# A change to a kernel

A Trainium2 kernel in raw Bass. Each change is traced through the code before it is run; then its result is given, and at the end why.

## The inputs

From the reference program:

~~~python
kernel_name = 'mk_audio_tower_d1_tok_audfeat512_r4_8c3b47'
~~~

The reference program's inputs, by name, type and shape:

~~~text
x: float32 [16, 64, 250]
L0_tok_conv_w: float32 [64, 1, 3]
L0_tok_conv_b: float32 [64]
L0_tok_lin_w: float32 [128, 64]
L0_tok_lin_b: float32 [128]
L0_tok_emb: float32 [64, 128]
L0_tok_ln_g: float32 [128]
L0_tok_ln_b: float32 [128]
L0_attn_kernel: float32 [3, 128, 128]
L0_ffn_W1: float32 [128, 128]
L0_ffn_b1: float32 [128]
L0_ffn_W2: float32 [128, 128]
L0_ffn_b2: float32 [128]
~~~

## The kernel

This version passes the check below.

~~~python
from contextlib import ExitStack
import concourse.bass as bass
from concourse import mybir
ALU = mybir.AluOpType
ACT = mybir.ActivationFunctionType
AX_X = mybir.AxisListType.X
F32 = mybir.dt.float32
BF16 = mybir.dt.bfloat16
EPS = 1e-5
SCORE_SCALE = 1.0 / 64 ** 0.5
def audio_tower(nc, x, tok_pack, weights, rows, out):
    NB, C, T = x.shape
    D = out.shape[2]
    H = T // 2
    NP = NB // 2
    DV = D + 1
    BIG = float(4 * T)
    x_pairs = x.rearrange("(k h) c t -> k (h c) t", h=2)
    out_pairs = out.rearrange("(j b) (a p) d -> j p (b a) d", b=2, p=H)
    with ExitStack() as ctx:
        def sb(name, shape, dt=F32):
            return ctx.enter_context(nc.sbuf_tensor(name, shape, dt))
        def sem(name):
            return ctx.enter_context(nc.semaphore(name))
        def bank(name):
            return ctx.enter_context(nc.psum_tensor(name, [128, 512], F32))
        bank_x = [bank("bank_x0"), bank("bank_x1")]
        bank_np, bank_v, bank_s0, bank_s1, bank_at, bank_o = (
            bank("bank_" + n) for n in ("np", "v", "s0", "s1", "at", "o"))
        x_ps = [t[0:H, 0:2 * D].rearrange("p (a d) -> p a d", a=2) for t in bank_x]
        n1t_ps = bank_np[:, 0:T]
        p_ps = bank_np[:, 0:T]
        v_ps = bank_v[0:H, 0:2 * D].rearrange("p (a d) -> p a d", a=2)
        s_ps = [t[0:H, 0:2 * T].rearrange("p (a t) -> p a t", a=2) for t in (bank_s0, bank_s1)]
        at_ps = bank_at[0:H, 0:2 * T].rearrange("p (c s) -> p c s", c=2)
        o_ps = bank_o[0:H, 0:2 * (D + 2)].rearrange("p (a d) -> p a d", a=2)
        sums_ps = bank_v[0:H, 0:T]
        t2_ps = [t[:, 0:2 * T] for t in bank_x]
        f1_ps = [bank_s0[:, 0:2 * T], bank_v[:, 0:2 * T]]
        y_ps = [t[0:H, :].rearrange("p (n d) -> p n d", d=D) for t in (bank_np, bank_at)]
        y_last_ps = bank_x[0][0:H, :].rearrange("p (n d) -> p n d", d=D)
        tok_w = sb("tok_w", [128, 2 * D + 4])
        lin_t = tok_w[:, 0:D]
        emb_b = tok_w[:, D + 4:2 * D + 4]
        conv_b = tok_w[:, D + 3:D + 4]
        lin_c = sb("lin_c", [128, D])
        lin_mean = sb("lin_mean", [128, 1])
        emb_mean = sb("emb_mean", [128, 1])
        emb_c = sb("emb_c", [128, D])
        mean_w = sb("mean_w", [128, H])
        cb_all = sb("cb_all", [H, D])
        cb_rest = sb("cb_rest", [C + 1, D])
        cb_rest2 = sb("cb_rest2", [C + 1, D])
        cb_hi = sb("cb_hi", [C + 1, D], BF16)
        cb_mid = sb("cb_mid", [C + 1, D], BF16)
        cb_rows = sb("cb_rows", [C + 1, D], BF16)
        warm = sb("warm", [128, 64], BF16)
        ones_b = sb("ones_b", [C + 1, H], BF16)
        w_sb = sb("w_sb", [128, 5 * D + 1])
        wq_t, wk_t, w_v, w1_t, w2_t = (w_sb[:, n * D:(n + 1) * D] for n in range(5))
        b1_col = w_sb[:, 5 * D:5 * D + 1]
        qk_w = sb("qk_w", [128, D])
        rows_sb = sb("rows_sb", [H, 3 * D])
        gamma = rows_sb[:, 0:D]
        beta_4, b2_4 = (rows_sb[:, n * D:(n + 1) * D].unsqueeze(1).broadcast_to((H, 4, D)) for n in (1, 2))
        ones_f = sb("ones_f", [H, H])
        ident = sb("ident", [128, 128])
        neg_half = sb("neg_half", [H, 4])
        eps = sb("eps", [H, 4])
        neg_one = sb("neg_one", [H, 4])
        one = sb("one", [H, 4])
        token_row = sb("token_row", [H, T])
        token_col = sb("token_col", [H, 2])
        x_head = sb("x_head", [128, 4, T + 2])
        x_slot = sb("x_slot", [128, T + 2])
        tap0 = sb("tap0", [128, T])
        tap01 = sb("tap01", [128, T])
        xc = sb("xc", [128, T])
        x_first = [sb(f"x_first{p}", [H, 2, D]) for p in range(2)]
        squared = sb("squared", [H, 4, D])
        var_x = sb("var_x", [H, 4])
        var_x_eps = sb("var_x_eps", [H, 4])
        rstd_x = sb("rstd_x", [H, 4])
        scaled = sb("scaled", [H, 4, D])
        h_all = sb("h_all", [H, NB, 2 * D])
        h_pairs = h_all[:, :, :].rearrange("p (k b) d -> p k (b d)", b=2)
        h_tiles = h_all[:, :, :].rearrange("p (k b) (a d) -> p k (b a) d", b=2, a=2)
        hb_all = sb("hb_all", [H, NP, 4, D])
        bn1 = sb("bn1", [H, 4, 6])
        mv1 = sb("mv1", [H, 4, 2])
        var1_eps = sb("var1_eps", [H, 4])
        neg_mean1 = sb("neg_mean1", [H, 4])
        rstd1 = sb("rstd1", [H, 4])
        shift1 = sb("shift1", [H, 4])
        n1 = [sb(f"n1_{p}", [H, 2, D]) for p in range(2)]
        n1t = [sb(f"n1t{p}", [128, T]) for p in range(2)]
        pt = [sb(f"pt{p}", [128, T]) for p in range(2)]
        v_sb = [sb(f"v{p}", [H, 2, DV]) for p in range(2)]
        neg_max = [sb(f"neg_max{p}", [H, 2]) for p in range(2)]
        a_sb = [sb(f"a{p}", [H, 2, T]) for p in range(2)]
        at_sb = [sb(f"at{p}", [H, 2, T]) for p in range(2)]
        row_sum = sb("row_sum", [H, 2])
        sum_diag = sb("sum_diag", [H, T])
        least = sb("least", [H, 1])
        cand0 = sb("cand0", [H, T])
        cand = sb("cand", [H, T])
        c0 = sb("c0", [H, 1])
        keep = sb("keep", [H, 2])
        rinv = sb("rinv", [H, 2])
        rinv_keep = sb("rinv_keep", [H, 2])
        bn2 = sb("bn2", [H, 4, 6])
        mv2 = sb("mv2", [H, 4, 2])
        var2_eps = sb("var2_eps", [H, 4])
        mean2 = sb("mean2", [H, NP, 4])
        rstd2 = sb("rstd2", [H, NP, 4])
        n2 = [sb(f"n2_{p}", [H, 4, D]) for p in range(2)]
        n2t = [sb(f"n2t{p}", [128, 2 * T]) for p in range(2)]
        g_sb = [sb(f"g{p}", [128, 2 * T]) for p in range(2)]
        landed_head = [sem(f"landed_x{k}") for k in range(4)]
        landed_x, landed_tok, landed_w, landed_rows, out_done = (
            sem(n) for n in ("landed_x", "landed_tok", "landed_w", "landed_rows", "out_done"))
        pads_zeroed, roots_consts, ident_zeroed, ident_ready, ones_ready, v_ones, iota_ready, tri_ready = (
            sem(n) for n in ("pads_zeroed", "roots_consts", "ident_zeroed", "ident_ready", "ones_ready",
                             "v_ones", "iota_ready", "tri_ready"))
        mean_w_ready, lin_centred, emb_centred, cb_mm, cb_ready, setup_step, qk_mm, qk_ready = (
            sem(n) for n in ("mean_w_ready", "lin_centred", "emb_centred", "cb_mm", "cb_ready", "setup_step",
                             "qk_mm", "qk_ready"))
        means_step, warm_ready, cb_all_ready, x_first_ready = (
            sem(n) for n in ("means_step", "warm_ready", "cb_all_ready", "x_first_ready"))
        tap0_ready, tap01_ready, conv_ready = (
            sem(n) for n in ("tap0_ready", "tap01_ready", "conv_ready"))
        xvar_ready, xvar_eps_ready, rstd_x_ready, x_scaled, h_ready = (
            sem(n) for n in ("xvar_ready", "xvar_eps_ready",
                             "rstd_x_ready", "x_scaled", "h_ready"))
        bn1_ready, stats1, eps1_ready, negm1_ready, rstd1_ready, shift1_ready, hb_ready = (
            sem(n) for n in ("bn1_ready", "stats1", "eps1_ready", "negm1_ready", "rstd1_ready",
                             "shift1_ready", "hb_ready"))
        stats2, eps2_ready, mean2_ready, rstd2_ready = (
            sem(n) for n in ("stats2", "eps2_ready", "mean2_ready", "rstd2_ready"))
        n2_ready, t2_mm, n2t_ready, f1_mm, gelu_ready, y_mm, y_ready = (
            sem(n) for n in ("n2_ready", "t2_mm", "n2t_ready", "f1_mm", "gelu_ready", "y_mm", "y_ready"))
        x_mm, n1_ready, n1t_mm, n1t_ready, p_mm, p_ready, v_mm, v_ready = (
            sem(n) for n in ("x_mm", "n1_ready", "n1t_mm", "n1t_ready", "p_mm", "p_ready", "v_mm", "v_ready"))
        s_mm, max_ready, exp_ready, at_mm, at_ready, o_mm, rinv_ready, keep_applied, resid_ready, bn2_ready = (
            sem(n) for n in ("s_mm", "max_ready", "exp_ready", "at_mm", "at_ready", "o_mm", "rinv_ready",
                             "keep_applied", "resid_ready", "bn2_ready"))
        sums_diagonal, sums_spread, sums_used, keep_ready = (
            sem(n) for n in ("sums_diagonal", "sums_spread", "sums_used", "keep_ready"))
        def after(value, first):
            return not isinstance(value, int) or value >= first
        block = ctx.enter_context(nc.Block())
        @block.sync
        def _(sp):
            sp.dma_start(x_head[:, 0, 1:T + 1], x_pairs[0]).then_inc(landed_head[0], 16)
            sp.dma_start(x_head[:, 1, 1:T + 1], x_pairs[1]).then_inc(landed_head[1], 16)
            sp.dma_start(w_sb[:, :], weights).then_inc(landed_w, 16)
            sp.dma_start(x_head[:, 2, 1:T + 1], x_pairs[2]).then_inc(landed_head[2], 16)
            sp.dma_start(x_head[:, 3, 1:T + 1], x_pairs[3]).then_inc(landed_head[3], 16)
            sp.dma_start(x_slot[:, 1:T + 1], x_pairs[4]).then_inc(landed_x, 16)
            with sp.Fori(5, NP) as k:
                sp.wait_ge(conv_ready, k)
                sp.dma_start(x_slot[:, 1:T + 1], x_pairs[k]).then_inc(landed_x, 16)
            with sp.Fori(0, NP - 1) as j:
                sp.wait_ge(y_ready, 2 * j + 2)
                sp.dma_start(out_pairs[j], hb_all[:, j, :, :]).then_inc(out_done, 16)
            for b in (NB - 2, NB - 1):
                sp.wait_ge(y_ready, b + 1)
                tiles = slice(2 * (b % 2), 2 * (b % 2) + 2)
                sp.dma_start(out_pairs[NP - 1][:, tiles, :], hb_all[:, NP - 1, tiles, :]).then_inc(out_done, 16)
            sp.wait_ge(out_done, 16 * (NP + 1))
        @block.gpsimd
        def _(pool):
            def first_tap(src):
                pool.tensor_scalar(tap0[:, :], src[:, 0:T], tok_w[:, D:D + 1], conv_b,
                                   ALU.mult, ALU.add).then_inc(tap0_ready, 1)
            def root_x(pair, par=0, m=2):
                tiles, done = slice(2 * par, 2 * par + 2 * m), 2 * pair + par + m
                pool.wait_ge(xvar_ready, 2 * done)
                pool.tensor_tensor(var_x_eps[:, tiles], var_x[:, tiles], eps[:, tiles], ALU.add)\
                    .then_inc(xvar_eps_ready, m)
                pool.wait_ge(xvar_eps_ready, done)
                pool.tensor_tensor(rstd_x[:, tiles], var_x_eps[:, tiles], neg_half[:, tiles], ALU.pow)\
                    .then_inc(rstd_x_ready, m)
            def root_1(pair, par=0, m=2):
                tiles, done = slice(2 * par, 2 * par + 2 * m), 2 * pair + par + m
                pool.wait_ge(stats1, done)
                pool.tensor_tensor(var1_eps[:, tiles], mv1[:, tiles, 1], eps[:, tiles], ALU.add).then_inc(eps1_ready, m)
                if after(pair, 1):
                    pool.tensor_tensor(neg_mean1[:, tiles], mv1[:, tiles, 0], neg_one[:, tiles], ALU.mult)\
                        .then_inc(negm1_ready, m)
                pool.wait_ge(eps1_ready, done)
                if after(done, 3):
                    pool.wait_ge(n1_ready, done - 2)
                pool.tensor_tensor(rstd1[:, tiles], var1_eps[:, tiles], neg_half[:, tiles], ALU.pow)\
                    .then_inc(rstd1_ready, m)
                if after(pair, 1):
                    pool.wait_ge(negm1_ready, done - 2)
                    pool.wait_ge(rstd1_ready, done)
                    pool.tensor_tensor(shift1[:, tiles], neg_mean1[:, tiles], rstd1[:, tiles], ALU.mult)\
                        .then_inc(shift1_ready, m)
            def root_2(k):
                pool.wait_ge(stats2, k + 1)
                pool.tensor_tensor(var2_eps[:, :], mv2[:, :, 1], eps[:, :], ALU.add).then_inc(eps2_ready, 1)
                pool.tensor_tensor(mean2[:, k, :], mv2[:, :, 0], one[:, :], ALU.mult).then_inc(mean2_ready, 1)
                pool.wait_ge(eps2_ready, k + 1)
                pool.tensor_tensor(rstd2[:, k, :], var2_eps[:, :], neg_half[:, :], ALU.pow).then_inc(rstd2_ready, 1)
            def add_beta(k):
                pool.wait_ge(x_scaled, 2 * k + 2)
                pool.tensor_tensor(h_tiles[:, k, :, :], scaled[:, :, :], beta_4, ALU.add).then_inc(h_ready, 2)
            def add_b2(k):
                pool.wait_ge(resid_ready, 2 * k + 2)
                pool.tensor_tensor(hb_all[:, k, :, :], h_tiles[:, k, :, :], b2_4, ALU.add).then_inc(hb_ready, 1)
            pool.memset(x_head[:, :, 0:1], 0.0).then_inc(pads_zeroed, 1)
            pool.memset(x_head[:, :, T + 1:T + 2], 0.0).then_inc(pads_zeroed, 1)
            pool.memset(x_slot[:, 0:1], 0.0).then_inc(pads_zeroed, 1)
            pool.memset(x_slot[:, T + 1:T + 2], 0.0).then_inc(pads_zeroed, 1)
            pool.memset(neg_half[:, :], -0.5).then_inc(roots_consts, 1)
            pool.memset(eps[:, :], EPS).then_inc(roots_consts, 1)
            pool.memset(neg_one[:, :], -1.0).then_inc(roots_consts, 1)
            pool.memset(one[:, :], 1.0).then_inc(roots_consts, 1)
            pool.memset(ident[:, :], 0.0).then_inc(ident_zeroed, 1)
            for p in range(2):
                pool.memset(v_sb[p][:, :, D:DV], 1.0).then_inc(v_ones, 1)
            pool.wait_ge(ident_zeroed, 1)
            pool.affine_select(out=ident[:, :], in_=ident[:, :], compare_op=ALU.not_equal, fill=1.0,
                               base=0, pattern=[[-1, 128]], channel_multiplier=1).then_inc(ident_ready, 1)
            pool.wait_ge(pads_zeroed, 4)
            pool.wait_ge(landed_tok, 16)
            pool.wait_ge(landed_head[0], 16)
            first_tap(x_head[:, 0, :])
            pool.iota(token_row[:, :], pattern=[[1, T]], base=0, channel_multiplier=0,
                      allow_small_or_imprecise_dtypes=True).then_inc(iota_ready, 1)
            pool.iota(token_col[:, :], pattern=[[H, 2]], base=0, channel_multiplier=1,
                      allow_small_or_imprecise_dtypes=True).then_inc(iota_ready, 1)
            pool.wait_ge(tap01_ready, 1)
            pool.wait_ge(landed_head[1], 16)
            first_tap(x_head[:, 1, :])
            pool.wait_ge(roots_consts, 4)
            root_x(0, 0, 1)
            root_x(0, 1, 1)
            root_1(0, 0, 1)
            root_x(1, 0, 1)
            root_1(0, 1, 1)
            pool.wait_ge(tap01_ready, 2)
            pool.wait_ge(landed_head[2], 16)
            first_tap(x_head[:, 2, :])
            root_x(1, 1, 1)
            root_1(1, 0, 1)
            pool.wait_ge(landed_head[3], 16)
            pool.wait_ge(tap01_ready, 3)
            first_tap(x_head[:, 3, :])
            root_1(1, 1, 1)
            root_x(2)
            pool.wait_ge(landed_rows, 16)
            add_beta(2)
            pool.wait_ge(landed_x, 16)
            pool.wait_ge(tap01_ready, 4)
            first_tap(x_slot)
            pool.wait_ge(landed_w, 16)
            for w in (w1_t, w2_t):
                pool.affine_select(out=w, in_=w, compare_op=ALU.is_ge, fill=0.0, base=0,
                                   pattern=[[1, D]], channel_multiplier=-1).then_inc(tri_ready, 1)
            with pool.Fori(1, NP - 4) as k:
                root_1(k + 1)
                root_x(k + 2)
                pool.wait_ge(landed_x, 16 * k + 16)
                pool.wait_ge(tap01_ready, k + 4)
                add_beta(k + 2)
                first_tap(x_slot)
                root_2(k - 1)
            for k in range(NP - 4, NP - 2):
                root_1(k + 1)
                root_x(k + 2)
                add_beta(k + 2)
                root_2(k - 1)
            root_1(NP - 1)
            root_2(NP - 3)
            add_b2(0)
            add_b2(1)
            root_2(NP - 2)
            add_b2(2)
            root_2(NP - 1)
            with pool.Fori(3, NP) as k:
                add_b2(k)
        @block.tensor
        def _(pe):
            def turn_n1(b, par):
                pe.wait_ge(n1_ready, b + 1)
                for a in range(2):
                    last = nc.tensor.transpose(n1t_ps[:, a * H:(a + 1) * H], n1[par][:, a, :], ident[0:H, 0:H])
                last.then_inc(n1t_mm, 1)
            def queries(b, par):
                pe.wait_ge(n1t_ready, b + 1)
                nc.tensor.matmul(p_ps, qk_w[:, :], n1t[par][:, :], start=True, stop=True).then_inc(p_mm, 1)
            def values(b, par):
                for a in range(2):
                    last = nc.tensor.matmul(v_ps[:, a, :], n1t[par][:, a * H:(a + 1) * H], w_v,
                                            start=True, stop=True)
                last.then_inc(v_mm, 1)
            def scores(b, par):
                pe.wait_ge(p_ready, b + 1)
                for a in range(2):
                    last = nc.tensor.matmul(s_ps[par][:, a, :], pt[par][:, a * H:(a + 1) * H], n1t[par][:, :],
                                            start=True, stop=True)
                last.then_inc(s_mm, 1)
            def turn_a(b, par):
                pe.wait_ge(exp_ready, b + 1)
                for a in range(2):
                    for c in range(2):
                        last = nc.tensor.transpose(at_ps[:, c, a * H:(a + 1) * H],
                                                   a_sb[par][:, a, c * H:(c + 1) * H], ident[0:H, 0:H])
                last.then_inc(at_mm, 1)
            def attend(b, par):
                pe.wait_ge(at_ready, b + 1)
                if after(b, 1):
                    pe.wait_ge(resid_ready, b)
                for a in range(2):
                    for c in range(2):
                        last = nc.tensor.matmul(o_ps[:, a, 0:DV], at_sb[par][:, c, a * H:(a + 1) * H],
                                                v_sb[par][:, c, :], start=(c == 0), stop=(c == 1))
                last.then_inc(o_mm, 1)
            def project(pair):
                pe.wait_ge(conv_ready, pair + 1)
                for a in range(2):
                    for par in range(2):
                        half = slice(par * C, (par + 1) * C)
                        nc.tensor.matmul(x_ps[par][:, a, :], xc[half, a * H:(a + 1) * H], lin_c[half, :],
                                         start=True, stop=False)
                    for par in range(2):
                        last = nc.tensor.matmul(x_ps[par][:, a, :], ones_b[:, 0:H], cb_rows[:, :],
                                                start=False, stop=True)
                        if a == 1:
                            last.then_inc(x_mm, 1)
            def keep_warm(count):
                for _ in range(count):
                    nc.tensor.matmul(bank_o[0:64, :], warm[:, :], warm[:, :].unsqueeze(1).broadcast_to((128, 8, 64)),
                                     start=True, stop=True)
            pe.wait_ge(warm_ready, 1)
            keep_warm(9)
            pe.wait_ge(ones_ready, 2)
            pe.wait_ge(mean_w_ready, 2)
            pe.wait_ge(emb_centred, 1)
            nc.tensor.matmul(bank_s0[0:H, 0:D], mean_w[:, :], emb_c[:, :], start=True, stop=True)\
                .then_inc(cb_mm, 1)
            keep_warm(1)
            pe.wait_ge(lin_centred, 1)
            pe.wait_ge(conv_ready, 1)
            for par in range(2):
                half = slice(par * C, (par + 1) * C)
                for a in range(2):
                    last = nc.tensor.matmul(x_ps[par][:, a, :], xc[half, a * H:(a + 1) * H], lin_c[half, :],
                                            start=True, stop=True)
                last.then_inc(x_mm, 1)
            pe.wait_ge(landed_w, 16)
            nc.tensor.matmul(bank_v[:, 0:D], wq_t, wk_t, start=True, stop=True).then_inc(qk_mm, 1)
            keep_warm(5)
            pe.wait_ge(cb_ready, 3)
            pe.wait_ge(x_first_ready, 2)
            project(1)
            keep_warm(9)
            pe.wait_ge(ident_ready, 1)
            turn_n1(0, 0)
            pe.wait_ge(qk_ready, 1)
            queries(0, 0)
            values(0, 0)
            scores(0, 0)
            turn_n1(1, 1)
            queries(1, 1)
            values(1, 1)
            pe.wait_ge(x_scaled, 4)
            project(2)
            turn_a(0, 0)
            scores(1, 1)
            turn_n1(2, 0)
            pe.wait_ge(v_ready, 2)
            pe.wait_ge(sums_diagonal, 1)
            nc.tensor.matmul(sums_ps, ones_f[:, :], sum_diag[:, :], start=True, stop=True).then_inc(sums_spread, 1)
            pe.wait_ge(v_ones, 2)
            attend(0, 0)
            pe.wait_ge(sums_used, 1)
            with pe.Fori(1, NP - 2) as k:
                queries(2 * k, 0)
                values(2 * k, 0)
                pe.wait_ge(x_scaled, 2 * k + 4)
                project(k + 2)
                turn_a(2 * k - 1, 1)
                scores(2 * k, 0)
                turn_n1(2 * k + 1, 1)
                attend(2 * k - 1, 1)
                queries(2 * k + 1, 1)
                values(2 * k + 1, 1)
                turn_a(2 * k, 0)
                scores(2 * k + 1, 1)
                turn_n1(2 * k + 2, 0)
                attend(2 * k, 0)
            for b in range(NB - 4, NB - 1):
                queries(b, b % 2)
                values(b, b % 2)
                turn_a(b - 1, 1 - b % 2)
                scores(b, b % 2)
                turn_n1(b + 1, 1 - b % 2)
                attend(b - 1, 1 - b % 2)
            def turn_n2(j, par):
                pe.wait_ge(n2_ready, j + 1)
                if after(j, 2):
                    pe.wait_ge(n2t_ready, j - 1)
                for n in range(4):
                    last = nc.tensor.transpose(t2_ps[par][:, n * H:(n + 1) * H], n2[par][:, n, :], ident[0:H, 0:H])
                last.then_inc(t2_mm, 1)
            def up(j, par):
                pe.wait_ge(n2t_ready, j + 1)
                if after(j, 2):
                    pe.wait_ge(gelu_ready, j - 1)
                nc.tensor.matmul(f1_ps[par], w1_t, n2t[par][:, :], start=True, stop=True).then_inc(f1_mm, 1)
            def down(j, par, banks=None):
                pe.wait_ge(gelu_ready, j + 1)
                if after(j, 2):
                    pe.wait_ge(y_ready, 2 * j - 2)
                for n in range(4):
                    bank = banks[n // 2] if banks else y_ps[par]
                    last = nc.tensor.matmul(bank[:, n, :], g_sb[par][:, n * H:(n + 1) * H], w2_t,
                                            start=True, stop=True)
                    if n % 2:
                        last.then_inc(y_mm, 1)
            queries(NB - 1, 1)
            values(NB - 1, 1)
            turn_n2(0, 0)
            turn_a(NB - 2, 0)
            scores(NB - 1, 1)
            turn_n2(1, 1)
            attend(NB - 2, 0)
            pe.wait_ge(tri_ready, 2)
            up(0, 0)
            turn_a(NB - 1, 1)
            up(1, 1)
            attend(NB - 1, 1)
            turn_n2(2, 0)
            down(0, 0)
            turn_n2(3, 1)
            up(2, 0)
            down(1, 1)
            with pe.Fori(1, NP // 2 - 1) as m:
                turn_n2(2 * m + 2, 0)
                up(2 * m + 1, 1)
                down(2 * m, 0)
                turn_n2(2 * m + 3, 1)
                up(2 * m + 2, 0)
                down(2 * m + 1, 1)
            up(NP - 1, 1)
            down(NP - 2, 0)
            down(NP - 1, 1, (y_ps[1], y_last_ps))
        @block.scalar
        def _(act):
            act.dma_start(tok_w[:, :], tok_pack).then_inc(landed_tok, 16)
            act.dma_start(rows_sb[:, :], rows.broadcast_to((H, 3 * D))).then_inc(landed_rows, 16)
            def squares(n, src=x_ps):
                nc.scalar.activation(squared[:, n, :], src[n // 2][:, n % 2, :], ACT.Square, scale=float(D) ** -0.5,
                                     accum_out=var_x[:, n:n + 1]).then_inc(xvar_ready, 1)
            def normalize_1(pair, par):
                act.wait_ge(shift1_ready, 2 * pair - 1 + par)
                for a in range(2):
                    n = 2 * par + a
                    last = nc.scalar.activation(n1[par][:, a, :], h_pairs[:, pair, n * D:(n + 1) * D], ACT.Identity,
                                                bias=shift1[:, n:n + 1], scale=rstd1[:, n:n + 1])
                last.then_inc(n1_ready, 1)
            def out_n1t(b, par):
                act.wait_ge(n1t_mm, b + 1)
                nc.scalar.activation(n1t[par][:, :], n1t_ps, ACT.Copy).then_inc(n1t_ready, 1)
            def out_p(b, par):
                act.wait_ge(p_mm, b + 1)
                nc.scalar.activation(pt[par][:, :], p_ps, ACT.Copy).then_inc(p_ready, 1)
            def out_v(b, par):
                act.wait_ge(v_mm, b + 1)
                nc.scalar.activation(v_sb[par][:, :, 0:D], v_ps, ACT.Copy).then_inc(v_ready, 1)
            def exps(b, par):
                act.wait_ge(max_ready, b + 1)
                for a in range(2):
                    last = nc.scalar.activation(a_sb[par][:, a, :], s_ps[par][:, a, :], ACT.Exp,
                                                bias=neg_max[par][:, a:a + 1])
                last.then_inc(exp_ready, 1)
            def out_at(b, par):
                act.wait_ge(at_mm, b + 1)
                nc.scalar.activation(at_sb[par][:, :, :], at_ps, ACT.Copy).then_inc(at_ready, 1)
            def step(k, xs=True):
                normalize_1(k, 1)
                out_p(2 * k, 0)
                out_v(2 * k, 0)
                if xs:
                    act.wait_ge(x_mm, 2 * k + 6)
                    squares(0)
                    squares(1)
                out_at(2 * k - 1, 1)
                if xs:
                    squares(2)
                    squares(3)
                out_n1t(2 * k + 1, 1)
                exps(2 * k, 0)
                out_p(2 * k + 1, 1)
                normalize_1(k + 1, 0)
                out_at(2 * k, 0)
                out_v(2 * k + 1, 1)
                out_n1t(2 * k + 2, 0)
                exps(2 * k + 1, 1)
            def head_squares(b, par):
                act.wait_ge(x_mm, b + 1)
                act.wait_ge(xvar_eps_ready, b - 1)
                squares(2 * par)
                squares(2 * par + 1)
            for n in range(4):
                act.wait_ge(x_first_ready, n // 2 + 1)
                squares(n, x_first)
            act.wait_ge(qk_mm, 1)
            nc.scalar.activation(qk_w[:, :], bank_v[:, 0:D], ACT.Copy, scale=SCORE_SCALE).then_inc(qk_ready, 1)
            head_squares(2, 0)
            head_squares(3, 1)
            out_n1t(0, 0)
            out_p(0, 0)
            out_v(0, 0)
            out_n1t(1, 1)
            out_p(1, 1)
            exps(0, 0)
            out_v(1, 1)
            normalize_1(1, 0)
            act.wait_ge(x_mm, 6)
            squares(0)
            squares(1)
            out_at(0, 0)
            squares(2)
            squares(3)
            out_n1t(2, 0)
            exps(1, 1)
            with act.Fori(1, NP - 2) as k:
                step(k)
            step(NP - 2, xs=False)
            def out_n2t(j, par):
                act.wait_ge(t2_mm, j + 1)
                if after(j, 2):
                    act.wait_ge(f1_mm, j - 1)
                nc.scalar.activation(n2t[par][:, :], t2_ps[par], ACT.Copy).then_inc(n2t_ready, 1)
            def gelu(j, par):
                act.wait_ge(f1_mm, j + 1)
                nc.scalar.activation(g_sb[par][:, :], f1_ps[par], ACT.Gelu, bias=b1_col).then_inc(gelu_ready, 1)
            normalize_1(NP - 1, 1)
            out_p(NB - 2, 0)
            out_v(NB - 2, 0)
            out_at(NB - 3, 1)
            out_n1t(NB - 1, 1)
            exps(NB - 2, 0)
            out_p(NB - 1, 1)
            out_v(NB - 1, 1)
            out_n2t(0, 0)
            out_at(NB - 2, 0)
            out_n2t(1, 1)
            exps(NB - 1, 1)
            out_at(NB - 1, 1)
            gelu(0, 0)
            with act.Fori(1, NP // 2) as m:
                for par in (1, 0):
                    out_n2t(2 * m + 1 - par, 1 - par)
                    gelu(2 * m - par, par)
            gelu(NP - 1, 1)
        @block.vector
        def _(dve):
            steps = [0]
            def chain(ins):
                steps[0] += 1
                ins.then_inc(setup_step, 1)
                dve.wait_ge(setup_step, steps[0])
            def second_tap(k, src):
                if isinstance(k, int) and k >= 1:
                    dve.wait_ge(conv_ready, k)
                dve.wait_ge(tap0_ready, k + 1)
                nc.vector.scalar_tensor_tensor(tap01[:, :], src[:, 1:T + 1], tok_w[:, D + 1:D + 2], tap0[:, :],
                                               ALU.mult, ALU.add).then_inc(tap01_ready, 1)
            def third_tap(k, src):
                dve.wait_ge(tap01_ready, k + 1)
                if after(k, 1):
                    dve.wait_ge(x_mm, 2 * k)
                nc.vector.scalar_tensor_tensor(xc[:, :], src[:, 2:T + 2], tok_w[:, D + 2:D + 3], tap01[:, :],
                                               ALU.mult, ALU.add).then_inc(conv_ready, 1)
            def scale_x(pair, par=0, m=2, src=x_ps):
                done = 2 * pair + par + m
                dve.wait_ge(rstd_x_ready, done)
                for n in range(2 * par, 2 * par + 2 * m):
                    last = nc.vector.scalar_tensor_tensor(scaled[:, n, :], src[n // 2][:, n % 2, :], rstd_x[:, n:n + 1],
                                                          gamma, ALU.mult, ALU.mult)
                last.then_inc(x_scaled, m)
            def stats_1(pair, par=0, m=2):
                dve.wait_ge(h_ready, 2 * pair + par + m)
                for n in range(2 * par, 2 * par + 2 * m):
                    last = nc.vector.bn_stats(bn1[:, n, :], h_pairs[:, pair, n * D:(n + 1) * D])
                last.then_inc(bn1_ready, m)
            def aggregate_1(par=0, m=2):
                for n in range(2 * par, 2 * par + 2 * m):
                    last = nc.vector.bn_aggr(mv1[:, n, :], bn1[:, n, :])
                last.then_inc(stats1, m)
            def head_h(pair, par, src):
                scale_x(pair, par, 1, src)
                dve.wait_ge(x_scaled, 2 * pair + par + 1)
                nc.vector.tensor_tensor(h_tiles[:, pair, 2 * par:2 * par + 2, :], scaled[:, 2 * par:2 * par + 2, :],
                                        beta_4[:, 0:2, :], ALU.add).then_inc(h_ready, 1)
            def head_stats(pair, par):
                b = 2 * pair + par
                stats_1(pair, par, 1)
                dve.wait_ge(bn1_ready, b + 1)
                if b >= 2:
                    dve.wait_ge(rstd1_ready, b - 1)
                    dve.wait_ge(n1_ready, b - 1)
                aggregate_1(par, 1)
            def head_n1(par):
                dve.wait_ge(rstd1_ready, par + 1)
                for n in (2 * par, 2 * par + 1):
                    last = nc.vector.tensor_scalar(n1[par][:, n % 2, :], h_tiles[:, 0, n, :], mv1[:, n, 0:1],
                                                   rstd1[:, n:n + 1], ALU.subtract, ALU.mult)
                last.then_inc(n1_ready, 1)
            def row_max(b, par):
                dve.wait_ge(s_mm, b + 1)
                nc.vector.tensor_reduce(neg_max[par][:, :], s_ps[par], AX_X, ALU.max, negate=True).then_inc(max_ready, 1)
            def residual(b):
                dve.wait_ge(o_mm, b + 1)
                nc.vector.reciprocal(rinv[:, :], o_ps[:, :, D]).then_inc(rinv_ready, 1)
                dve.wait_ge(rinv_ready, b + 1)
                nc.vector.tensor_tensor(rinv_keep[:, :], rinv[:, :], keep[:, :], ALU.mult).then_inc(keep_applied, 1)
                dve.wait_ge(keep_applied, b + 1)
                for a in range(2):
                    h = h_all[:, b, a * D:(a + 1) * D]
                    last = nc.vector.scalar_tensor_tensor(h, o_ps[:, a, 0:D], rinv_keep[:, a:a + 1], h,
                                                          ALU.mult, ALU.add)
                last.then_inc(resid_ready, 1)
            def stats_2(k, par):
                dve.wait_ge(resid_ready, 2 * k + 1 + par)
                for n in (2 * par, 2 * par + 1):
                    last = nc.vector.bn_stats(bn2[:, n, :], h_pairs[:, k, n * D:(n + 1) * D])
                last.then_inc(bn2_ready, 1)
            def aggregate_2():
                for n in range(4):
                    last = nc.vector.bn_aggr(mv2[:, n, :], bn2[:, n, :])
                last.then_inc(stats2, 1)
            nc.vector.memset(warm[:, :], 1.0).then_inc(warm_ready, 1)
            nc.vector.memset(mean_w[0:C, :], 1.0 / C).then_inc(mean_w_ready, 1)
            nc.vector.memset(mean_w[C:, :], 1.0).then_inc(mean_w_ready, 1)
            nc.vector.memset(ones_b[:, :], 1.0).then_inc(ones_ready, 1)
            nc.vector.memset(ones_f[:, :], 1.0).then_inc(ones_ready, 1)
            chain(nc.vector.memset(cb_rows[:, :], 0.0))
            dve.wait_ge(landed_tok, 16)
            nc.vector.tensor_reduce(lin_mean[:, :], lin_t, AX_X, ALU.add).then_inc(means_step, 1)
            nc.vector.tensor_reduce(emb_mean[:, :], emb_b, AX_X, ALU.add).then_inc(means_step, 1)
            dve.wait_ge(means_step, 2)
            nc.vector.tensor_scalar(lin_mean[:, :], lin_mean[:, :], 1.0 / D, None, ALU.mult).then_inc(means_step, 1)
            nc.vector.tensor_scalar(emb_mean[:, :], emb_mean[:, :], 1.0 / D, None, ALU.mult).then_inc(means_step, 1)
            dve.wait_ge(means_step, 4)
            nc.vector.tensor_scalar(emb_c[:, :], emb_b, emb_mean[:, :], None, ALU.subtract)\
                .then_inc(emb_centred, 1)
            second_tap(0, x_head[:, 0, :])
            nc.vector.tensor_scalar(lin_c[:, :], lin_t, lin_mean[:, :], None, ALU.subtract).then_inc(lin_centred, 1)
            third_tap(0, x_head[:, 0, :])
            dve.wait_ge(cb_mm, 1)
            cb_ps = bank_s0[0:C + 1, 0:D]
            nc.vector.tensor_copy(cb_all[:, :], bank_s0[0:H, 0:D]).then_inc(cb_all_ready, 1)
            chain(nc.vector.tensor_copy(cb_hi[:, :], cb_ps))
            chain(nc.vector.tensor_tensor(cb_rest[:, :], cb_ps, cb_hi[:, :], ALU.subtract))
            dve.wait_ge(cb_all_ready, 1)
            for par in range(2):
                dve.wait_ge(x_mm, par + 1)
                nc.vector.tensor_tensor(x_first[par][:, :, :], x_ps[par], cb_all[:, :].unsqueeze(1).broadcast_to((H, 2, D)),
                                        ALU.add).then_inc(x_first_ready, 1)
            chain(nc.vector.tensor_copy(cb_mid[:, :], cb_rest[:, :]))
            chain(nc.vector.tensor_tensor(cb_rest2[:, :], cb_rest[:, :], cb_mid[:, :], ALU.subtract))
            nc.vector.tensor_copy(cb_rows[0:1, :], cb_hi[0:1, :]).then_inc(cb_ready, 1)
            nc.vector.tensor_copy(cb_rows[32:33, :], cb_mid[32:33, :]).then_inc(cb_ready, 1)
            nc.vector.tensor_copy(cb_rows[64:65, :], cb_rest2[64:65, :]).then_inc(cb_ready, 1)
            second_tap(1, x_head[:, 1, :])
            third_tap(1, x_head[:, 1, :])
            dve.wait_ge(landed_rows, 16)
            head_h(0, 0, x_first)
            head_stats(0, 0)
            head_h(0, 1, x_first)
            head_n1(0)
            head_stats(0, 1)
            head_h(1, 0, x_ps)
            head_n1(1)
            head_stats(1, 0)
            second_tap(2, x_head[:, 2, :])
            row_max(0, 0)
            third_tap(2, x_head[:, 2, :])
            head_h(1, 1, x_ps)
            head_stats(1, 1)
            second_tap(3, x_head[:, 3, :])
            dve.wait_ge(exp_ready, 1)
            chain(nc.vector.tensor_reduce(row_sum[:, :], s_ps[0], AX_X, ALU.add))
            for a in range(2):
                last = nc.vector.tensor_scalar(sum_diag[:, a * H:(a + 1) * H], ident[0:H, 0:H], row_sum[:, a:a + 1],
                                               None, ALU.mult)
            last.then_inc(sums_diagonal, 1)
            row_max(1, 1)
            dve.wait_ge(sums_spread, 1)
            chain(nc.vector.tensor_reduce(least[:, :], sums_ps, AX_X, ALU.min))
            nc.vector.tensor_scalar(cand0[:, :], sums_ps, least[:, :], BIG, ALU.is_gt, ALU.mult).then_inc(sums_used, 1)
            third_tap(3, x_head[:, 3, :])
            scale_x(2)
            dve.wait_ge(sums_used, 1)
            dve.wait_ge(iota_ready, 2)
            chain(nc.vector.tensor_tensor(cand[:, :], cand0[:, :], token_row[:, :], ALU.add))
            chain(nc.vector.tensor_reduce(c0[:, :], cand[:, :], AX_X, ALU.min))
            nc.vector.tensor_scalar(keep[:, :], token_col[:, :], c0[:, :], None, ALU.not_equal).then_inc(keep_ready, 1)
            def from_scores(k):
                stats_2(k - 1, 0)
                residual(2 * k - 1)
                stats_2(k - 1, 1)
                scale_x(k + 2)
                dve.wait_ge(bn2_ready, 2 * k)
                row_max(2 * k + 1, 1)
                aggregate_2()
            dve.wait_ge(keep_ready, 1)
            residual(0)
            stats_1(2)
            dve.wait_ge(bn1_ready, 6)
            dve.wait_ge(shift1_ready, 2)
            aggregate_1()
            row_max(2, 0)
            second_tap(4, x_slot)
            third_tap(4, x_slot)
            from_scores(1)
            with dve.Fori(2, NP - 3) as k:
                residual(2 * k - 2)
                stats_1(k + 1)
                dve.wait_ge(bn1_ready, 2 * k + 4)
                second_tap(k + 3, x_slot)
                aggregate_1()
                third_tap(k + 3, x_slot)
                row_max(2 * k, 0)
                from_scores(k)
            def finish(j, y, first=0, m=2):
                tiles = slice(2 * first, 2 * first + 2 * m)
                dve.wait_ge(hb_ready, j + 1)
                dve.wait_ge(y_mm, 2 * j + first + m)
                nc.vector.tensor_tensor(hb_all[:, j, tiles, :], y[:, tiles, :], hb_all[:, j, tiles, :],
                                        ALU.add).then_inc(y_ready, m)
            def normalize_2(j, par):
                dve.wait_ge(mean2_ready, j + 1)
                dve.wait_ge(rstd2_ready, j + 1)
                if after(j, 2):
                    dve.wait_ge(t2_mm, j - 1)
                for n in range(4):
                    last = nc.vector.tensor_scalar(n2[par][:, n, :], h_pairs[:, j, n * D:(n + 1) * D],
                                                   mean2[:, j, n:n + 1], rstd2[:, j, n:n + 1],
                                                   ALU.subtract, ALU.mult)
                last.then_inc(n2_ready, 1)
            for k in range(NP - 3, NP):
                residual(2 * k - 2)
                if k < NP - 1:
                    stats_1(k + 1)
                    dve.wait_ge(bn1_ready, 2 * k + 4)
                    aggregate_1()
                else:
                    normalize_2(1, 1)
                row_max(2 * k, 0)
                stats_2(k - 1, 0)
                residual(2 * k - 1)
                if k < NP - 2:
                    scale_x(k + 2)
                elif k < NP - 1:
                    normalize_2(0, 0)
                row_max(2 * k + 1, 1)
                stats_2(k - 1, 1)
                dve.wait_ge(bn2_ready, 2 * k)
                dve.wait_ge(rstd2_ready, k - 1)
                aggregate_2()
            residual(NB - 2)
            stats_2(NP - 1, 0)
            normalize_2(2, 0)
            normalize_2(3, 1)
            residual(NB - 1)
            stats_2(NP - 1, 1)
            dve.wait_ge(bn2_ready, NB)
            dve.wait_ge(rstd2_ready, NP - 1)
            aggregate_2()
            for j in range(4, NP):
                normalize_2(j, j % 2)
                finish(j - 4, y_ps[j % 2])
            for j in range(NP - 4, NP - 1):
                finish(j, y_ps[j % 2])
            finish(NP - 1, y_ps[1], 0, 1)
            finish(NP - 1, y_last_ps, 1, 1)
def kernel(x, L0_tok_conv_w, L0_tok_conv_b, L0_tok_lin_w, L0_tok_lin_b, L0_tok_emb, L0_tok_ln_g, L0_tok_ln_b,
           L0_attn_kernel, L0_ffn_W1, L0_ffn_b1, L0_ffn_W2, L0_ffn_b2):
    import numpy as np
    import concourse.bacc as bacc
    from concourse.bass_utils import run_bass_kernel_spmd
    tok = np.concatenate([L0_tok_lin_w.T, L0_tok_conv_w[:, 0, :], L0_tok_conv_b[:, None]], axis=1)
    emb = np.concatenate([L0_tok_emb, L0_tok_lin_b[None, :],
                          np.zeros((2 * tok.shape[0] - L0_tok_emb.shape[0] - 1, L0_tok_emb.shape[1]), L0_tok_emb.dtype)])
    arrays = {
        "x_dram": np.ascontiguousarray(x),
        "tok_dram": np.ascontiguousarray(np.concatenate([np.concatenate([tok, tok], axis=0), emb], axis=1)),
        "weights_dram": np.ascontiguousarray(np.concatenate(
            [L0_attn_kernel[0].T, L0_attn_kernel[1].T, L0_attn_kernel[2], L0_ffn_W1.T, L0_ffn_W2.T,
             L0_ffn_b1[:, None]], axis=1)),
        "rows_dram": np.ascontiguousarray(np.concatenate([L0_tok_ln_g, L0_tok_ln_b, L0_ffn_b2])[None, :]),
    }
    nc = bacc.Bacc("TRN2", target_bir_lowering=False, num_devices=1)
    args = [nc.dram_tensor(n, a.shape, mybir.dt.from_np(a.dtype), kind="ExternalInput").ap()
            for n, a in arrays.items()]
    out_shape = (x.shape[0], x.shape[2], L0_tok_lin_w.shape[0])
    args.append(nc.dram_tensor("out_dram", out_shape, F32, kind="ExternalOutput").ap())
    audio_tower(nc, *args)
    r = run_bass_kernel_spmd(nc, [arrays], core_ids=[0])
    return r.results[0]["out_dram"]
~~~

## The check

Each version is built for the chip and then run in the instruction-level simulator with its race detector on. The run must end, and the outputs must be finite and agree with the reference within bounds. A version can fail by a data race, a semaphore race, a deadlock, NaN or inf, wrong values, a read of memory that it has not written, or a refusal by the build. The simulator fills memory that was never written with NaN and refuses most reads of bytes that still belong to an earlier tile. The race detector takes semaphore waits and drains, with what follows from them, as order. Queue order serves between TensorE's matmuls and transposes, except in the row-tile case below; on another engine it does not order a compute instruction's write after an earlier compute instruction's read, whatever the distance. It also counts as data races, when nothing orders them, two engines on one PSUM bank and 32-partition quadrant, reads included; two matmuls from different row tiles of one tiling mode into one bank and quadrant; and two Pool instructions in which different Q7 cores both read or both write the same 16 partitions, the cores being counted from each operand's start partition. A wait on an engine's compute instruction covers its earlier compute instructions. Most reads of SBUF or PSUM bytes last written under another tensor's name are refused, padding included.

## Change 1, to the kernel above

~~~diff
--- before.py
+++ after.py
@@ -14,7 +14,6 @@
     H = T // 2
     NP = NB // 2
     DV = D + 1
-    BIG = float(4 * T)
     x_pairs = x.rearrange("(k h) c t -> k (h c) t", h=2)
     out_pairs = out.rearrange("(j b) (a p) d -> j p (b a) d", b=2, p=H)
     with ExitStack() as ctx:
@@ -63,7 +62,6 @@
         rows_sb = sb("rows_sb", [H, 3 * D])
         gamma = rows_sb[:, 0:D]
         beta_4, b2_4 = (rows_sb[:, n * D:(n + 1) * D].unsqueeze(1).broadcast_to((H, 4, D)) for n in (1, 2))
-        ones_f = sb("ones_f", [H, H])
         ident = sb("ident", [128, 128])
         neg_half = sb("neg_half", [H, 4])
         eps = sb("eps", [H, 4])
@@ -99,10 +97,8 @@
         neg_max = [sb(f"neg_max{p}", [H, 2]) for p in range(2)]
         a_sb = [sb(f"a{p}", [H, 2, T]) for p in range(2)]
         at_sb = [sb(f"at{p}", [H, 2, T]) for p in range(2)]
-        row_sum = sb("row_sum", [H, 2])
-        sum_diag = sb("sum_diag", [H, T])
+        key_sum = sb("key_sum", [128, 1])
         least = sb("least", [H, 1])
-        cand0 = sb("cand0", [H, T])
         cand = sb("cand", [H, T])
         c0 = sb("c0", [H, 1])
         keep = sb("keep", [H, 2])
@@ -144,8 +140,8 @@
         s_mm, max_ready, exp_ready, at_mm, at_ready, o_mm, rinv_ready, keep_applied, resid_ready, bn2_ready = (
             sem(n) for n in ("s_mm", "max_ready", "exp_ready", "at_mm", "at_ready", "o_mm", "rinv_ready",
                              "keep_applied", "resid_ready", "bn2_ready"))
-        sums_diagonal, sums_spread, sums_used, keep_ready = (
-            sem(n) for n in ("sums_diagonal", "sums_spread", "sums_used", "keep_ready"))
+        key_sum_ready, sums_spread, sums_used, keep_ready = (
+            sem(n) for n in ("key_sum_ready", "sums_spread", "sums_used", "keep_ready"))
         def after(value, first):
             return not isinstance(value, int) or value >= first
         block = ctx.enter_context(nc.Block())
@@ -228,9 +224,9 @@
             pool.wait_ge(landed_tok, 16)
             pool.wait_ge(landed_head[0], 16)
             first_tap(x_head[:, 0, :])
-            pool.iota(token_row[:, :], pattern=[[1, T]], base=0, channel_multiplier=0,
+            pool.iota(token_row[:, :], pattern=[[-1, T]], base=T, channel_multiplier=0,
                       allow_small_or_imprecise_dtypes=True).then_inc(iota_ready, 1)
-            pool.iota(token_col[:, :], pattern=[[H, 2]], base=0, channel_multiplier=1,
+            pool.iota(token_col[:, :], pattern=[[-H, 2]], base=T, channel_multiplier=-1,
                       allow_small_or_imprecise_dtypes=True).then_inc(iota_ready, 1)
             pool.wait_ge(tap01_ready, 1)
             pool.wait_ge(landed_head[1], 16)
@@ -337,7 +333,7 @@
                                      start=True, stop=True)
             pe.wait_ge(warm_ready, 1)
             keep_warm(9)
-            pe.wait_ge(ones_ready, 2)
+            pe.wait_ge(ones_ready, 1)
             pe.wait_ge(mean_w_ready, 2)
             pe.wait_ge(emb_centred, 1)
             nc.tensor.matmul(bank_s0[0:H, 0:D], mean_w[:, :], emb_c[:, :], start=True, stop=True)\
@@ -373,8 +369,8 @@
             scores(1, 1)
             turn_n1(2, 0)
             pe.wait_ge(v_ready, 2)
-            pe.wait_ge(sums_diagonal, 1)
-            nc.tensor.matmul(sums_ps, ones_f[:, :], sum_diag[:, :], start=True, stop=True).then_inc(sums_spread, 1)
+            pe.wait_ge(key_sum_ready, 1)
+            nc.tensor.matmul(sums_ps, key_sum[:, :].broadcast_to((128, H)), pt[0][:, :], start=True, stop=True).then_inc(sums_spread, 1)
             pe.wait_ge(v_ones, 2)
             attend(0, 0)
             pe.wait_ge(sums_used, 1)
@@ -640,7 +636,6 @@
             nc.vector.memset(mean_w[0:C, :], 1.0 / C).then_inc(mean_w_ready, 1)
             nc.vector.memset(mean_w[C:, :], 1.0).then_inc(mean_w_ready, 1)
             nc.vector.memset(ones_b[:, :], 1.0).then_inc(ones_ready, 1)
-            nc.vector.memset(ones_f[:, :], 1.0).then_inc(ones_ready, 1)
             chain(nc.vector.memset(cb_rows[:, :], 0.0))
             dve.wait_ge(landed_tok, 16)
             nc.vector.tensor_reduce(lin_mean[:, :], lin_t, AX_X, ALU.add).then_inc(means_step, 1)
@@ -686,22 +681,17 @@
             head_h(1, 1, x_ps)
             head_stats(1, 1)
             second_tap(3, x_head[:, 3, :])
-            dve.wait_ge(exp_ready, 1)
-            chain(nc.vector.tensor_reduce(row_sum[:, :], s_ps[0], AX_X, ALU.add))
-            for a in range(2):
-                last = nc.vector.tensor_scalar(sum_diag[:, a * H:(a + 1) * H], ident[0:H, 0:H], row_sum[:, a:a + 1],
-                                               None, ALU.mult)
-            last.then_inc(sums_diagonal, 1)
+            nc.vector.tensor_reduce(key_sum[:, :], n1t[0][:, :], AX_X, ALU.add).then_inc(key_sum_ready, 1)
             row_max(1, 1)
             dve.wait_ge(sums_spread, 1)
             chain(nc.vector.tensor_reduce(least[:, :], sums_ps, AX_X, ALU.min))
-            nc.vector.tensor_scalar(cand0[:, :], sums_ps, least[:, :], BIG, ALU.is_gt, ALU.mult).then_inc(sums_used, 1)
+            dve.wait_ge(iota_ready, 2)
+            nc.vector.scalar_tensor_tensor(cand[:, :], sums_ps, least[:, :], token_row[:, :],
+                                           ALU.is_le, ALU.mult).then_inc(sums_used, 1)
             third_tap(3, x_head[:, 3, :])
             scale_x(2)
             dve.wait_ge(sums_used, 1)
-            dve.wait_ge(iota_ready, 2)
-            chain(nc.vector.tensor_tensor(cand[:, :], cand0[:, :], token_row[:, :], ALU.add))
-            chain(nc.vector.tensor_reduce(c0[:, :], cand[:, :], AX_X, ALU.min))
+            chain(nc.vector.tensor_reduce(c0[:, :], cand[:, :], AX_X, ALU.max))
             nc.vector.tensor_scalar(keep[:, :], token_col[:, :], c0[:, :], None, ALU.not_equal).then_inc(keep_ready, 1)
             def from_scores(k):
                 stats_2(k - 1, 0)
~~~

### Trace

**Step 1, the diff by hunk.**
- `BIG`, `ones_f`, `row_sum`, `sum_diag` and `cand0` go. `key_sum` [128, 1] arrives.
- Semaphore `sums_diagonal` is replaced by `key_sum_ready`.
- `token_row` becomes T - t. `token_col` becomes T - (aH + p).
- PE's wait on `ones_ready` falls from 2 to 1, and the memset of `ones_f` goes.
- The `sums_ps` matmul (bank_v) now takes broadcast `key_sum` as stationary and `pt[0]` as moving.
- DVE loses `dve.wait_ge(exp_ready, 1)`, the reduce of `s_ps[0]` and the two diagonal products. It gains a reduce of `n1t[0]` into `key_sum`.
- `cand` is made by one `scalar_tensor_tensor` (`is_le`, `mult`) from `sums_ps`, `least` and `token_row`. `c0` becomes a max, and the wait on `iota_ready` moves earlier.

**Step 2, shapes and algebra.** `cb_ps = bank_s0[0:C + 1, ...]` and the 128-row tiles fit C = 64, D = 128, H = 128, T = 256. A score is s[q, t] = sum over d of pt[d, q] * n1t[d, t]. Its row sum is the sum over d of pt[d, q] * key_sum[d]. The new matmul gives out[i, q] = that sum on all H partitions. The scale already sits in `qk_w`, so the values match the old ones up to fp32 rounding.

**Step 3, selection.** The old code took the smallest t whose sum is not above `least`. The new `cand` is T - t there and 0 elsewhere. Its max is T minus the first such t, at least 1. `token_col` equals T - token, so `not_equal` gives 0 for exactly that token. The result is the same, ties included.

**Step 4, counts.** `ones_ready` has one increment left, from `ones_b`, and PE waits for 1. `key_sum_ready` gets 1 and PE waits for 1. `iota_ready` gets 2 before Pool's later work, and DVE waits for 2. `sums_used` is incremented once, by the instruction that makes `cand`, and waited on before the `c0` reduce. `chain` counts through `steps`, so fewer calls cause no mismatch.

**Step 5, operand legality.** `cand` has one PSUM tensor (`sums_ps`) and one SBUF tensor (`token_row`), starting at partition 0. The Trainium skill's PSUM page allows at most one PSUM tensor input, which is met. The stationary operand has 128 partitions from dim 0 and step 0 over H columns. `pt[0]` is [128, 256] fp32, and its output of 256 columns fits one bank.

**Step 6, is `n1t[0]` written before the new reduce?** ACT writes it in `out_n1t(0, 0)` and raises `n1t_ready` to 1. PE's `queries(0, 0)` waits for that, and `scores(0, 0)` raises `s_mm` to 1 later on PE. DVE's `row_max(0, 0)` waited for `s_mm` 1 earlier in its stream. The read after write is ordered.

**Step 7, who overwrites `n1t[0]` next?** ACT does, in `out_n1t(2, 0)`: `act.wait_ge(n1t_mm, b + 1)`, so `n1t_mm` >= 3. Is the DVE reduce finished by then? `n1t_mm` 3 comes from `turn_n1(2, 0)` on PE. The printed PE order is:
- `pe.wait_ge(x_scaled, 4)`, `project(2)`, `turn_a(0, 0)`, `scores(1, 1)`, `turn_n1(2, 0)`;
- only then `pe.wait_ge(v_ready, 2)` and `pe.wait_ge(key_sum_ready, 1)`.

So the wait on `key_sum_ready` stands after the transpose whose increment releases ACT's write.

**Step 8, does an indirect chain close it?** Each wait before that write goes back to DVE work as follows.
- `x_scaled` 4 comes from `head_h(1, 1, x_ps)`, ahead of the reduce.
- `project(2)` needs `conv_ready` 3, from `third_tap(2, ...)`, also ahead.
- `turn_a(0, 0)` needs `exp_ready` 1, which needs `max_ready` 1 from `row_max(0, 0)`, ahead.
- `scores(1, 1)` needs `p_ready` 2, from ACT behind PE, whose `turn_n1(1, 1)` needs `n1_ready` 2 from `head_n1(1)`, ahead.
- `turn_n1(2, 0)` needs `n1_ready` 3, from `normalize_1(1, 0)`. That needs `shift1_ready` 1, from Pool's `root_1(1, 0, 1)`, which needs `stats1` 3 from `head_stats(1, 0)`, ahead.
- Pool's earlier `root_x(1, 1, 1)` needs `xvar_ready` 8 from ACT, and `first_tap` of slice 2 needs `tap01_ready` 2, ahead.
- ACT itself waits for `x_mm` 6 and `at_mm` 1, covered by the same PE items. `exps(1, 1)`, which needs `max_ready` 2 from after the reduce, is issued after `out_n1t(2, 0)`.

No wait on this path is met by the reduce or by anything later on DVE. DVE's read of `n1t[0]` and ACT's write of it are unordered: a write after read across engines, on all 128 partitions.

**Step 9, did the old code have it?** It read `s_ps[0]`, whose next writer is `scores(2, 0)` on PE, after the `sums_diagonal` wait. That was ordered. The new source has an earlier overwriter, which the handshake does not cover.

**Step 10, the other accesses.** `pt[0]` is rewritten by `out_p(2, 0)` after `p_mm` 3, and `queries(2, 0)` follows the sums matmul on PE, whose matmuls complete in order. That read is safe. Bank_v is overwritten by that matmul only after `v_ready` 2, and `values(2, 0)` comes after `sums_used` 1, which covers both DVE reads of `sums_ps`. The removed `exp_ready` wait guarded the `s_ps[0]` read against ACT's read of the same bank. That DVE read is gone, so the wait's removal leaves bank_s0 clean.

**Step 11, weighing.** Values, counts and operands hold up. The unordered pair on `n1t[0]` is in straight-line code and does not depend on data. Even if DVE happens to read early, the race detector would find no wait between the two. The forecast is a data race between the `key_sum` reduce and `out_n1t(2, 0)`.

Verdict before the run: it fails with a data race (chance of passing: 4 in 100).

### Result

The version failed with a data race.

~~~text
RaceCondition: Single-core race (core 0)
WRITE(n1t0) without proper synchronization with prior op READ(n1t0) which is DVE instruction #62, but this WRITE is only synchronized with DVE instructions through #55.
Prior Instruction I-1050 : DVE TensorReduce out=[dt.float32@key_sum_set:[[1, 128], [1, 1]]] in=[dt.float32@n1t0_set:[[250, 128], [1, 250]]] op=AluOpType.add axis=AxisListType.X  update:S[key_sum_ready]++1
Current Instruction I-767 : ACT Activation wait:S[n1t_mm]>=3 out=[dt.float32@n1t0_set:[[250, 128], [1, 250]]] in=[dt.float32@bank_np_set:[[512, 128], [1, 250]], 0, 1, 0] func=ActivationFunctionType.Copy  update:S[n1t_ready]++1
~~~

## Trying a fix

Steps 7 and 8 found this fault. The message's I-1050 is the `key_sum` reduce, DVE #62; I-767, waiting for `n1t_mm` >= 3, is `out_n1t(2, 0)`. Its known DVE order ends at #55. ACT needs `key_sum_ready` 1 before that write.

~~~diff
--- before.py
+++ after.py
@@ -524,4 +524,5 @@
             squares(2)
             squares(3)
+            act.wait_ge(key_sum_ready, 1)
             out_n1t(2, 0)
             exps(1, 1)
~~~

The new wait places the overwrite of `n1t[0]` after the DVE reduce. It should not deadlock: the reduce and the DVE work ahead of it need only ACT work before `out_n1t(2, 0)`. The semaphore has one increment, and two waits for it are harmless. The lost `exp_ready` wait and `chain` calls are covered by `sums_spread`, the `least` chain and the wait for `sums_used`. A hidden race or a changed choice of token remains a small risk. Chance of passing: 91 in 100.

The patched version passed the check.

The run confirms that the race on `n1t[0]` is gone and that the counts and waits complete in the simulator; the patched version was not run on a chip. The patch cures the fault. It gives up the freedom of ACT to run `out_n1t(2, 0)` ahead of the reduce. Moving PE's `pe.wait_ge(key_sum_ready, 1)` before `turn_n1(2, 0)` would mend it too, but was not run.

## Why change 1 failed

The check's rule decides the case: a write after a read on another engine needs a semaphore wait, or what follows from one, that covers the read. Before the change DVE made no read of `n1t[0]`, so `n1t_mm` >= 3 was enough for its overwrite. The old source `s_ps[0]` was protected by PE's wait on `sums_diagonal` ahead of `scores(2, 0)`.

A chip is exposed too. The Trainium skill's architecture page says engines run independently and calls unsynchronized access to the same memory a real hazard. A late reduce could sum block 2's values and choose the wrong token for `keep` (not run).

The trace in hindsight. Steps 7 and 8 decided it and hold. The message's #55 agrees with `x_scaled` 4 as the last DVE event covered.

Step 2 is false in "H = 128, T = 256": the message prints 250 columns for `n1t0`, so T = 250 and H = 125. Step 5 repeats it in "[128, 256]" and "output of 256 columns"; both are 250 columns. One bank still holds them, and the race is untouched.

The patched version keeps the new selection arithmetic, the broadcast matmul and the dropped `exp_ready` wait, so the doubts closed in steps 3, 5 and 10 are settled for this check.

To carry over. When a reduction is moved to a different source buffer, find that buffer's next writer and check that the reader's signal, or that of a later compute instruction or drain on the reader's engine, is waited on before the event that releases the writer, or by the writer itself, not merely before the result is used.
